# A change to a kernel

A Trainium2 kernel in raw Bass. Each change is traced through the code before it is run; then its result is given, and at the end why.

## The inputs

From the reference program:

~~~python
kernel_name = 'mk_metaformer_d2_conv_nchw512_r4_e0ccdc'
~~~

The reference program's inputs, by name, type and shape:

~~~text
x: float32 [16, 128, 24, 24]
L0_conv_codebook: float32 [1024]
L0_conv_bias: float32 [128]
L0_ffn_Wg: float32 [128, 8]
L0_ffn_W1: float32 [8, 128, 512]
L0_ffn_W2: float32 [8, 512, 128]
L1_conv_bias: float32 [128]
L1_conv_up_filter: float32 [12]
L1_conv_down_filter: float32 [12]
L1_ffn_router_w: float32 [128, 8]
L1_ffn_w1: float32 [8, 128, 256]
L1_ffn_w2: float32 [8, 256, 128]
L1_ffn_w3: float32 [8, 128, 256]
~~~

## The kernel

This version passes the check below. Parts that the changes do not touch are left out, as marked.

~~~python
from contextlib import ExitStack, contextmanager
import numpy as np
import concourse.bass as bass
from concourse import mybir
F32 = mybir.dt.float32
F32R = mybir.dt.float32r
BF16 = mybir.dt.bfloat16
I32 = mybir.dt.int32
U32 = mybir.dt.uint32
ALU = mybir.AluOpType
ACT = mybir.ActivationFunctionType
AX = mybir.AxisListType
P = 128
IMAGES, SIDE = 16, 24
PIXELS = SIDE * SIDE
TOKENS = IMAGES * PIXELS
TILES = TOKENS // P
EXPERTS = 8
FF = 512
BLOCKS = 2 * TILES + EXPERTS
TABLE = BLOCKS + 8
REGION = TOKENS + P
SPARE = TABLE - 2 * TILES
PAY = 132
DEST, WEIGHT = P, P + 1
NORM_STEPS, PICK_STEPS, PLACE_STEPS = 3, 5, 4
CGS, CIN = 5, 26
CP = CGS * SIDE
LAST_CIN = P - CIN * (CGS - 1)
LAST_P = (CGS - 1) * SIDE
TAPS, HALO = 7, 3
WPAD = SIDE + 2 * HALO
NW = SIDE * IMAGES
KLEN = TAPS * CP
WRING, NRING = 4, 3
ROWS = 5
TPX = ROWS * SIDE
QT = 5
IG = 4
IMAGE_GROUPS = IMAGES // IG
GROUPS = IMAGE_GROUPS * QT
NC = IG * P
CHOICES = 2 * IG
ANSWERS = GROUPS * TPX * CHOICES
FIR = 12
UP = 58
PAIRS = UP // 2
PPX = 2 * UP
N_UP = 2 * ROWS + 4
N_DOWN = 2 * ROWS
GAIN = float(np.sqrt(2.0))
@contextmanager
def stage_semaphores(nc, prefix):
    taken = []
    def named(name):
        taken.append(nc.alloc_semaphore(name=prefix + name))
        return taken[-1]
    yield named
    nc.clear_and_free_semaphores(taken)
    nc.all_engine_barrier()
def pixels(q):
    return (ROWS if q < QT - 1 else SIDE - ROWS * (QT - 1)) * SIDE
def tile_of(dram, ig, q):
    v = dram.rearrange("(n p) c -> p n c", p=PIXELS)
    return v[q * TPX:q * TPX + pixels(q), bass.ds(ig * IG, IG), :]
def need(eng, sem, value, beat=None):
    if isinstance(value, int) and value <= 0:
        return
    eng.wait_ge(sem, value)
    if beat is not None:
        eng.sem_inc(beat, 1)
def last_user(n, ring, turn):
    return n - ring if n >= ring else max(m for m in range(turn) if m % ring == n) - turn
def groups(eng, step, between=None):
    for q in range(QT):
        step(0, q)
    if between is not None:
        between()
    with eng.Fori(1, IMAGE_GROUPS) as ig:
        for q in range(QT):
            step(ig, q)
def before(ig, q):
    if q:
        return ig, q - 1
    return None if isinstance(ig, int) and ig == 0 else (ig - 1, QT - 1)
class Chain:
    def __init__(self, eng, sem, base=0):
        self.eng, self.sem, self.base, self.n = eng, sem, base, 0
    def after(self, ins, beat=None):
        ins.then_inc(self.sem, 1)
        self.n += 1
        need(self.eng, self.sem, self.base + self.n, beat)
def conv0_phase(nc, io, r, xs, x):
    with ExitStack() as ctx:
        sb = lambda n, s, d=F32: ctx.enter_context(nc.sbuf_tensor(n, s, d))
# ... lines 96 to 105 left out
        ps_stat = [ctx.enter_context(nc.psum_tensor(f"c0_ps{i}", [P, 512], F32)) for i in range(4)]
        ps = [ctx.enter_context(nc.psum_tensor(f"c0_acc{i}", [P, 512], F32)) for i in range(4)]
# ... lines 108 to 115 left out
        Q = NW // 4
# ... lines 117 to 155 left out
            def square(q):
                act.wait_ge(centred, q + 1)
                nc.scalar.activation(sq[0:CP, quarter(q), 0:LAST_CIN], cen[0:CP, quarter(q), 0:LAST_CIN], ACT.Square)
                nc.scalar.activation(sq[0:LAST_P, quarter(q), LAST_CIN:CIN], cen[0:LAST_P, quarter(q), LAST_CIN:CIN], ACT.Square
                                     ).then_inc(squared, 1)
            def high_w(i):
                act.wait_ge(w_in[i % WRING], 16 * (i // WRING + 1))
                if i >= 2:
                    act.wait_ge(acc_ready, i - 1)
                nc.scalar.activation(wh[0:CP, i % 2], wring[0:CP, i % WRING], ACT.Copy).then_inc(wh_ready, 1)
            def high_x(i):
                act.wait_ge(normed, i + 1)
                nc.scalar.activation(ph[0:CP, i % 2], nrm[0:CP, i % NRING], ACT.Copy).then_inc(ph_ready, 1)
            def scale_out(i):
                act.wait_ge(acc_ready, i + 1)
                acc = ps[i % 4][0:CP, 0:NW].rearrange("p (a b t) -> p a b t", b=2, t=IG)
                for odd in range(2):
                    ins = nc.scalar.activation(acc[:, :, odd, :], acc[:, :, odd, :], ACT.Identity, bias=bias[0:CP, i:i + 1],
                                               scale=osign[0:CP, (i + odd) % 2:(i + odd) % 2 + 1])
                ins.then_inc(scaled, 1)
# ... lines 176 to 195 left out
            def mean(q):
                pe.wait_ge(summed, q + 1)
                nc.tensor.matmul(ps_stat[q][0:CP, 0:Q], mean_w[0:CP], part[0:CP, quarter(q)], start=True, stop=True
                                 ).then_inc(mean_ready, 1)
            def variance(q):
                pe.wait_ge(var_summed, q + 1)
                nc.tensor.matmul(ps_stat[q][0:CP, Q:2 * Q], mean_w[0:CP], part[0:CP, quarter(q)], start=True, stop=True
                                 ).then_inc(var_ready, 1)
# ... lines 204 to 222 left out
            def add_up(q):
                dve.wait_ge(x_in[q], 16)
                nc.vector.tensor_reduce(part[0:CP, quarter(q)], x[0:CP, quarter(q), :], AX.X, ALU.add).then_inc(summed, 1)
            def centre(q):
                dve.wait_ge(mean_ready, q + 1)
                nc.vector.tensor_tensor(cen[0:CP, quarter(q), :], x[0:CP, quarter(q), :],
                                        ps_stat[q][0:CP, 0:Q].unsqueeze(2).to_broadcast([CP, Q, CIN]), ALU.subtract
                                        ).then_inc(centred, 1)
            def sum_squares(q):
                if q == 0:
                    dve.wait_ge(cleared, 1)
                dve.wait_ge(squared, q + 1)
                nc.vector.tensor_reduce(part[0:CP, quarter(q)], sq[0:CP, quarter(q), :], AX.X, ALU.add).then_inc(var_summed, 1)
            def add_eps(q):
                dve.wait_ge(var_ready, q + 1)
                return nc.vector.tensor_scalar(rstd[0:CP, quarter(q)], ps_stat[q][0:CP, Q:2 * Q], 1e-6, None, ALU.add)
            def low_w(i):
                dve.wait_ge(wh_ready, i + 1)
                nc.vector.tensor_tensor(wl[0:CP, i % 2], wring[0:CP, i % WRING], wh[0:CP, i % 2].bitcast(F32), ALU.subtract
                                        ).then_inc(w_free, 1)
            def low_x(i):
                dve.wait_ge(ph_ready, i + 1)
                nc.vector.tensor_tensor(pl[0:CP, i % 2], nrm[0:CP, i % NRING], ph[0:CP, i % 2].bitcast(F32), ALU.subtract
                                        ).then_inc(split_ready, 1)
            def add_out(i):
                dve.wait_ge(scaled, i + 1)
                nc.vector.tensor_tensor(x[0:CP, :, i], ps[i % 4][0:CP, 0:NW], x[0:CP, :, i], ALU.add).then_inc(acc_free, 1)
# ... lines 250 to 285 left out
class Routing:
    def __init__(self, nc, ctx):
        sb = lambda n, s, d=F32: ctx.enter_context(nc.sbuf_tensor(n, s, d))
        self.x = sb("x", [P, GROUPS, IG, P])
        self.ident = sb("ident", [P, P])
        self.before = sb("before", [P, P], BF16)
# ... lines 292 to 302 left out
class ExpertWeights:
    def __init__(self, nc, ctx, layer):
        sb = lambda n, d=F32: ctx.enter_context(nc.sbuf_tensor(f"{n}_{layer}", [P, EXPERTS * FF], d))
        self.w1h, self.w1l, self.w2 = sb("w1h", F32R), sb("w1l", F32R), sb("w2")
        self.w1f = self.w1l[:].bitcast(F32)
def weights_load(wt, eng, io, layer, w_in):
    k2 = FF // P if layer == 0 else FF // P // 2
    eng.dma_start(wt.w1f, io[f"w1_{layer}"].rearrange("p e f -> p (e f)")).then_inc(w_in, 16)
    eng.dma_start(wt.w2[:].rearrange("p (e k) -> p e k", e=EXPERTS)[:, :, 0:k2 * P],
                  io[f"w2_{layer}"].rearrange("p e c d -> p e (c d)")).then_inc(w_in, 16)
class Norm:
    def __init__(self, nc, ctx, sem, name, eps):
        sb = lambda n, s: ctx.enter_context(nc.sbuf_tensor(f"{name}_{n}", s, F32))
        self.nc, self.eps = nc, eps
        self.stats, self.mv = sb("stats", [P, IG, 6]), sb("mv", [P, IG, 2])
        self.rstd, self.shift = sb("rstd", [P, IG]), sb("shift", [P, IG])
        self.chain, self.beat = sem(f"{name}_chain"), sem(f"{name}_beat")
        self.var_ready, self.std_ready, self.shifted, self.act_beat, self.applied = (sem(f"{name}_{n}") for n in ("var", "std", "shift", "act_beat", "applied"))
def norm_measure(m, dve, ig, q, x):
    nc, px, g = m.nc, pixels(q), QT * ig + q
    ch = Chain(dve, m.chain, NORM_STEPS * g)
    for t in range(IG):
        ins = nc.vector.bn_stats(m.stats[0:px, t, :], x[:, t, :])
    ch.after(ins, m.beat)
    for t in range(IG):
        ins = nc.vector.bn_aggr(m.mv[0:px, t, :], m.stats[0:px, t, :])
    ch.after(ins)
    nc.vector.tensor_scalar(m.rstd[0:px], m.mv[0:px, :, 1], m.eps, None, ALU.add).then_inc(m.var_ready, 1)
def norm_root(m, act, ig, q):
    px = pixels(q)
    need(act, m.var_ready, QT * ig + q + 1)
    m.nc.scalar.activation(m.rstd[0:px], m.rstd[0:px], ACT.Sqrt).then_inc(m.std_ready, 1)
def norm_scale(m, dve, ig, q):
    nc, px, g = m.nc, pixels(q), QT * ig + q
    ch = Chain(dve, m.chain, NORM_STEPS * g + 2)
    need(dve, m.std_ready, g + 1)
    ch.after(nc.vector.reciprocal(m.rstd[0:px], m.rstd[0:px]))
def norm_apply(m, dve, ig, q, out, x):
    px = pixels(q)
    for t in range(IG):
        ins = m.nc.vector.tensor_scalar(out[:, t, :], x[:, t, :], m.mv[0:px, t, 0:1], m.rstd[0:px, t:t + 1],
                                           ALU.subtract, ALU.mult)
    ins.then_inc(m.applied, 1)
def norm_shift(m, dve, ig, q):
    px = pixels(q)
    m.nc.vector.scalar_tensor_tensor(m.shift[0:px], m.mv[0:px, :, 0], -1.0, m.rstd[0:px], ALU.mult, ALU.mult
                                     ).then_inc(m.shifted, 1)
def norm_apply_by_act(m, act, ig, q, out, x):
    px = pixels(q)
    need(act, m.shifted, QT * ig + q + 1, m.act_beat)
    for t in range(IG):
        ins = m.nc.scalar.activation(out[:, t, :], x[:, t, :], ACT.Identity, bias=m.shift[0:px, t:t + 1],
                                     scale=m.rstd[0:px, t:t + 1])
    ins.then_inc(m.applied, 1)
class Router:
    def __init__(self, nc, ctx, sem, r, layer, xs, passed=None):
        sb = lambda n, s, d=F32: ctx.enter_context(nc.sbuf_tensor(f"r{layer}_{n}", s, d))
        ps = lambda n: ctx.enter_context(nc.psum_tensor(f"r{layer}_ps_{n}", [P, 512], F32))
        self.nc, self.r, self.layer, self.xs = nc, r, layer, xs
        self.norm = Norm(nc, ctx, sem, f"ln{layer}", 1e-5)
        self.xn = sb("xn", [P, QT, 2, IG, PAY])
        self.xnt = sb("xnt", [P, IG, P])
# ... lines 365 to 382 left out
def route_clear(ro, pool):
    ro.nc.gpsimd.memset(ro.xn[:], 0.0).then_inc(ro.cleared, 1)
    ro.nc.gpsimd.memset(ro.earlier[:], 0.0).then_inc(ro.cleared, 1)
def route_dest(ro, dve, ig, q):
    px = pixels(q)
    if isinstance(ig, int) and ig == 0 and q == 0:
        dve.wait_ge(ro.cleared, 2)
    need(dve, ro.scattered[q], 16 * CHOICES * ig)
    ro.nc.vector.tensor_copy(
        ro.xn[0:px, q, :, :, DEST].bitcast(I32),
        ro.r.dest[0:px, bass.ds(QT * ig + q, 1), :].rearrange("p a (t k) -> p k (a t)", k=2))
def route_normalise(ro, dve, ig, q):
    px = pixels(q)
    route_dest(ro, dve, ig, q)
    norm_apply(ro.norm, dve, ig, q, ro.xn[0:px, q, 0, :, 0:P],
                    ro.r.x[0:px, bass.ds(QT * ig + q, 1)].rearrange("p a t c -> p (a t) c"))
def route_normalise_by_act(ro, act, ig, q):
    px = pixels(q)
    if isinstance(ig, int) and ig == 0 and q == 0:
        act.wait_ge(ro.cleared, 2)
    need(act, ro.scattered[q], 16 * CHOICES * ig)
    norm_apply_by_act(ro.norm, act, ig, q, ro.xn[0:px, q, 0, :, 0:P],
                      ro.r.x[0:px, bass.ds(QT * ig + q, 1)].rearrange("p a t c -> p (a t) c"))
def route_copy_rows(ro, act, ig, q):
    px = pixels(q)
    need(act, ro.norm.applied, QT * ig + q + 1)
    ro.nc.scalar.activation(ro.xn[0:px, q, 1, :, 0:P], ro.xn[0:px, q, 0, :, 0:P], ACT.Copy).then_inc(ro.xn_ready, 1)
def route_turn(ro, pe, ig, q):
    px, g = pixels(q), QT * ig + q
    need(pe, ro.norm.applied, g + 1)
    need(pe, ro.xnt_ready, g)
    for t in range(IG):
        ins = ro.nc.tensor.transpose(ro.ps_t[:, t * P:t * P + px], ro.xn[0:px, q, 0, t, 0:P], ro.r.ident[0:px, 0:px])
    ins.then_inc(ro.turned, 1)
def route_copy_turned(ro, act, ig, q):
    px, g = pixels(q), QT * ig + q
    need(act, ro.turned, g + 1)
    need(act, ro.logits_ready, g)
    ro.nc.scalar.activation(ro.xnt[:, :, 0:px], ro.ps_t[:].rearrange("p (t x) -> p t x", x=P)[:, :, 0:px], ACT.Copy
                              ).then_inc(ro.xnt_ready, 1)
def route_logits(ro, pe, ig, q):
    px, g = pixels(q), QT * ig + q
    need(pe, ro.xnt_ready, g + 1)
    need(pe, ro.picked_ready, g)
    for t in range(IG):
        ins = ro.nc.tensor.matmul(ro.ps_l[0:px, t * EXPERTS:(t + 1) * EXPERTS], ro.xnt[:, t, 0:px],
                                    ro.r.wg[:, ro.layer, :], start=True, stop=True)
    ins.then_inc(ro.logits_ready, 1)
def route_pick(ro, dve, ig, q):
    nc, px, g = ro.nc, pixels(q), QT * ig + q
    ch = Chain(dve, ro.chain, (PICK_STEPS + PLACE_STEPS) * g)
    need(dve, ro.logits_ready, g + 1, ro.dve_beat)
    cols = lambda t: ro.ps_l[0:px, t * EXPERTS:(t + 1) * EXPERTS]
    for t in range(IG):
        ins = nc.vector.max(ro.top[0:px, t, :], cols(t))
    ch.after(ins, ro.dve_beat)
    for t in range(IG):
        ins = nc.vector.max_index(ro.top_at[0:px, t, :], ro.top[0:px, t, :], cols(t))
    nc.vector.tensor_tensor(ro.gap[0:px], ro.top[0:px, :, 1], ro.top[0:px, :, 0], ALU.subtract).then_inc(ro.gap_ready, 1)
    ch.after(ins)
    ch.after(nc.vector.tensor_tensor(ro.onehot[0:px], ro.r.iota8[0:px].rearrange("p (t k) e -> p t k e", k=2),
                                     ro.top_at[0:px, :, 0:2].unsqueeze(3).to_broadcast([px, IG, 2, EXPERTS]), ALU.is_equal))
    ch.after(nc.vector.tensor_tensor(ro.picked[0:px], ro.onehot[0:px, :, 0, :], ro.onehot[0:px, :, 1, :], ALU.add))
    dve.sem_inc(ro.picked_ready, 1)
    nc.vector.tensor_reduce(ro.group_sum[0:px], ro.picked[0:px].rearrange("p t e -> p e t"), AX.X, ALU.add
                            ).then_inc(ro.chain, 1)
def route_exponent(ro, act, ig, q):
    px, g = pixels(q), QT * ig + q
    need(act, ro.gap_ready, g + 1)
    ro.nc.scalar.activation(ro.ex[0:px], ro.gap[0:px], ACT.Exp).then_inc(ro.exp_ready, 1)
def route_ranks(ro, pe, ig, q):
    nc, px, g = ro.nc, pixels(q), QT * ig + q
    need(pe, ro.picked_ready, g + 1)
    out = lambda t: ro.ps_rank[0:px, t * EXPERTS:IG * EXPERTS]
    nc.tensor.matmul(out(0), ro.r.before[0:px, 0:px], ro.picked[0:px].rearrange("p t e -> p (t e)"), start=True, stop=False)
    for t in range(IG - 1):
        nc.tensor.matmul(out(t + 1), ro.r.ones[0:px, 0:px],
                         ro.picked[0:px, t, :].unsqueeze(1).to_broadcast([px, IG - 1 - t, EXPERTS]), start=False, stop=False)
    nc.tensor.matmul(out(0), ro.r.ones[:, 0:px], ro.earlier[:].unsqueeze(1).to_broadcast([P, IG, EXPERTS]),
                     start=False, stop=True).then_inc(ro.rank_ready, 1)
def route_place(ro, dve, ig, q):
    nc, px, g = ro.nc, pixels(q), QT * ig + q
    ch = Chain(dve, ro.chain, (PICK_STEPS + PLACE_STEPS) * g + PICK_STEPS)
    need(dve, ro.exp_ready, g + 1)
    nc.vector.tensor_scalar(ro.den[0:px], ro.ex[0:px], 1.0, None, ALU.add)
    need(dve, ro.rank_ready, g + 1)
    need(dve, ro.chain, ch.base)
    nc.vector.tensor_tensor(ro.earlier[0:px], ro.earlier[0:px], ro.group_sum[0:px], ALU.add)
    ch.after(nc.vector.tensor_tensor(ro.rank[0:px], ro.ps_rank[0:px, 0:IG * EXPERTS], ro.r.region[0:px], ALU.add))
    nc.vector.reciprocal(ro.xn[0:px, q, 0, :, WEIGHT], ro.den[0:px])
    rank = ro.rank[0:px].rearrange("p (t e) -> p t e", e=EXPERTS).unsqueeze(2).to_broadcast([px, IG, 2, EXPERTS])
    ch.after(nc.vector.tensor_tensor(ro.prod[0:px], ro.onehot[0:px], rank, ALU.mult))
    nc.vector.tensor_tensor(ro.xn[0:px, q, 1, :, WEIGHT], ro.ex[0:px], ro.xn[0:px, q, 0, :, WEIGHT], ALU.mult)
    ch.after(nc.vector.tensor_reduce(ro.slot_f[0:px], ro.prod[0:px].rearrange("p t k e -> p (t k) e"), AX.X, ALU.add))
    need(dve, ro.scattered[q], 16 * CHOICES * ig)
    ch.after(nc.vector.tensor_copy(ro.slot[0:px, q], ro.slot_f[0:px]))
    dve.sem_inc(ro.slot_ready, 1)
def route_scatter(ro, pool, ig, q):
    px, g = pixels(q), QT * ig + q
    need(pool, ro.xn_ready, g + 1, ro.pool_beat)
    need(pool, ro.slot_ready, g + 1, ro.pool_beat)
    for t in range(IG):
        for k in range(2):
            c = 2 * t + k
            ro.nc.gpsimd.indirect_dma_start(ro.xs, bass.IndirectOffsetOnAxis(ap=ro.slot[0:px, q, c:c + 1], axis=0),
                                              ro.xn[0:px, q, k, t, :], None).then_inc(ro.scattered[q], 16)
def route_count_all(ro, pe):
    pe.wait_ge(ro.chain, (PICK_STEPS + PLACE_STEPS) * GROUPS)
    ro.nc.tensor.matmul(ro.ps_rank[:, 0:EXPERTS], ro.r.ones[:], ro.earlier[:], start=True, stop=True
                          ).then_inc(ro.counted, 1)
def route_make_table(ro, dve):
    nc, r = ro.nc, ro.r
    ch = Chain(dve, ro.chain, (PICK_STEPS + PLACE_STEPS) * GROUPS)
    dve.wait_ge(ro.counted, 1)
    ch.after(nc.vector.tensor_copy(ro.count[:], ro.ps_rank[:, 0:EXPERTS]))
    nc.vector.tensor_tensor(ro.tail_i[:], ro.count[0:1], r.region[0:1, 0:EXPERTS], ALU.add).then_inc(ro.tail_ready, 1)
    ch.after(nc.vector.tensor_scalar(ro.nblk_i[:], ro.count[:], float(P - 1), None, ALU.add))
    ch.after(nc.vector.tensor_scalar(ro.nblk_i[:], ro.nblk_i[:], 7, None, ALU.arith_shift_right))
    ch.after(nc.vector.tensor_copy(ro.nblk[:], ro.nblk_i[:]))
    ch.after(nc.vector.tensor_copy(ro.upto[:, 0:1], ro.nblk[:, 0:1]))
    for e in range(1, EXPERTS):
        ch.after(nc.vector.tensor_tensor(ro.upto[:, e:e + 1], ro.upto[:, e - 1:e], ro.nblk[:, e:e + 1], ALU.add))
    wide = lambda v: v[0:1, :].unsqueeze(1).to_broadcast([1, TABLE, EXPERTS])
    block_no = r.block_no[:].unsqueeze(2).to_broadcast([1, TABLE, EXPERTS])
    ch.after(nc.vector.tensor_tensor(ro.passed[:], block_no, wide(ro.upto), ALU.is_ge))
    t_e, t_prev, t_j, t_f = ro.t_e, ro.t_prev, ro.t_j, ro.t_f
    ch.after(nc.vector.tensor_reduce(t_e[:], ro.passed[:], AX.X, ALU.add))
    ch.after(nc.vector.tensor_tensor(ro.passed[:], ro.passed[:], wide(ro.nblk), ALU.mult))
    ch.after(nc.vector.tensor_reduce(t_prev[:], ro.passed[:], AX.X, ALU.add))
    ch.after(nc.vector.tensor_tensor(t_j[:], r.block_no[:], t_prev[:], ALU.subtract))
    ch.after(nc.vector.tensor_scalar(t_j[:], t_j[:], float(P), None, ALU.mult))
    ch.after(nc.vector.scalar_tensor_tensor(t_f[:], t_e[:], float(REGION), t_j[:], ALU.mult, ALU.add))
    nc.vector.tensor_copy(r.table[:, 0, :], t_f[:])
    ch.after(nc.vector.tensor_scalar(t_e[:], t_e[:], float(EXPERTS - 1), None, ALU.min))
    n, shift = TABLE, 1
    while shift < 8:
        n -= shift
        ch.after(nc.vector.scalar_tensor_tensor(t_e[:, 0:n], t_e[:, shift:shift + n], float(EXPERTS ** shift), t_e[:, 0:n],
                                                ALU.mult, ALU.add))
        shift *= 2
    nc.vector.tensor_copy(r.table[:, 1, 0:n], t_e[:, 0:n])
def route_store_tails(ro, sp):
    sp.wait_ge(ro.tail_ready, 1)
    for e in range(EXPERTS):
        end = sp.value_load(ro.tail_i[0:1, e:e + 1], min_val=0, max_val=EXPERTS * REGION - P)
        sp.dma_start(ro.xs[bass.ds(end, P), :], ro.r.blank[:, e, :]).then_inc(ro.tails, 16)
    sp.wait_ge(ro.tails, 16 * EXPERTS)
def route_finish(ro, pool):
    for q in range(QT):
        pool.wait_ge(ro.scattered[q], 16 * CHOICES * IMAGE_GROUPS)
def route0_phase(nc, io, r, wt, xs, c0_x, x1d):
    with ExitStack() as ctx:
        sem = ctx.enter_context(stage_semaphores(nc, "r0_"))
        ro = Router(nc, ctx, sem, r, 0, xs)
        fa, fb = (ctx.enter_context(nc.sbuf_tensor(n, [P, N_UP * PPX], F32)) for n in ("factor_a", "factor_b"))
        down_b = ctx.enter_context(nc.sbuf_tensor("down_b", [P, N_DOWN * TPX], F32))
# ... lines 539 to 541 left out
        def store_x(eng, ig):
            eng.dma_start(x1d[ig].rearrange("g h w t c -> (g h) (w t c)"),
                          c0_x[0:CP, ig * SIDE * IG:(ig + 1) * SIDE * IG, :].rearrange("p n c -> p (n c)")).then_inc(x_out[ig], 16)
        block = ctx.enter_context(nc.Block())
        LAST = (IMAGE_GROUPS - 1, QT - 1)
        @block.sync
        def _(sp):
            store_x(sp, 0)
            def load(ig, q):
                if q == 0:
                    sp.wait_ge(x_out[ig], 16)
                if ig:
                    sp.wait_ge(ro.norm.applied, QT * (ig - 1) + q + 1)
                for cg in range(CGS):
                    cw = CIN if cg < CGS - 1 else LAST_CIN
# ... lines 557 to 559 left out
            def load_weights():
                for dst, name in ((fa, "up_a"), (fb, "up_b"), (r.down, "down_a"), (down_b, "down_b")):
                    sp.dma_start(dst[:], io[name].rearrange("p m k -> p (m k)")).then_inc(factors_in, 16)
                weights_load(wt, sp, io, 0, w_in)
# ... lines 564 to 571 left out
        def _(act):
# ... lines 573 to 575 left out
            def step(ig, q):
                last = before(ig, q)
                norm_root(ro.norm, act, ig, q)
                if last:
                    route_exponent(ro, act, *last)
                route_copy_rows(ro, act, ig, q)
                route_copy_turned(ro, act, ig, q)
# ... lines 583 to 589 left out
        def _(pool):
            route_clear(ro, pool)
            groups(pool, lambda ig, q: route_scatter(ro, pool, ig, q))
            route_finish(ro, pool)
        @block.tensor
        def _(pe):
            def step(ig, q):
                last = before(ig, q)
                if last:
                    route_ranks(ro, pe, *last)
                route_turn(ro, pe, ig, q)
                route_logits(ro, pe, ig, q)
# ... lines 602 to 605 left out
        def _(dve):
            def step(ig, q):
                last = before(ig, q)
                need(dve, x_in[q], 16 * CGS * (ig + 1), ro.norm.beat)
                norm_measure(ro.norm, dve, ig, q, r.x[0:pixels(q), bass.ds(QT * ig + q, 1)].rearrange("p a t c -> p (a t) c"))
                if last:
                    route_pick(ro, dve, *last)
                norm_scale(ro.norm, dve, ig, q)
                route_normalise(ro, dve, ig, q)
                if last:
                    route_place(ro, dve, *last)
# ... lines 617 to 627 left out
def expert_phase(nc, r, wt, layer, xs, ys):
    chunks = FF // P if layer == 0 else FF // P // 2
    HID = chunks * P
    with ExitStack() as ctx:
        sb = lambda n, s, d=F32: ctx.enter_context(nc.sbuf_tensor(f"e{layer}_{n}", s, d))
        sem = ctx.enter_context(stage_semaphores(nc, f"e{layer}_"))
        ps = lambda n: [ctx.enter_context(nc.psum_tensor(f"e{layer}_ps_{n}{i}", [P, 512], F32)) for i in range(2)]
        U, AHEAD = 8, 7
# ... lines 636 to 647 left out
        STEPS = BLOCKS // U
        def steps(eng, step):
            for s in range(U):
                step(0, s, True)
            with eng.Fori(1, STEPS) as it:
                for s in range(U):
                    step(it, s, False)
# ... lines 655 to 657 left out
            def load(b, slot, again):
                start = row(b)
                if again:
                    sp.wait_ge(x_split, b - U + 1)
                sp.dma_start(xg[:, slot, :], xs[bass.ds(start, P), :]).then_inc(x_in[slot], 16)
            for s in range(AHEAD):
                load(s, s, False)
            def step(it, s, first):
                b = U * it + s
                load(b + AHEAD, (s + AHEAD) % U, not first or s + AHEAD >= U)
# ... lines 668 to 671 left out
        def _(pool):
            def step(it, s, first):
                pool.wait_ge(y_ready, U * it + s + 1)
                pool.sem_inc(pool_beat, 1)
                nc.gpsimd.indirect_dma_start(ys, bass.IndirectOffsetOnAxis(ap=dest[:, s:s + 1], axis=0),
                                             y[:, s, :], None).then_inc(stored[s], 16)
            steps(pool, step)
            for s in range(U):
                pool.wait_ge(stored[s], 16 * STEPS)
        @block.tensor
        def _(pe):
            def experts_from(b):
                return pe.value_load(r.table[0:1, 1, bass.ds(b, 1)], min_val=0, max_val=EXPERTS ** 8 - 1)
            def weights_of(experts, n):
                return ((experts >> (3 * n)) & (EXPERTS - 1)) * FF
            def turn_x(b, s, turn_no, early):
                pe.wait_ge(x_in[s % U], 16 * (turn_no + 1))
                if not early:
                    pe.wait_ge(x_split, b - 1)
                nc.tensor.transpose(ps_x[s % 2][:, 0:P], xg[:, s % U, 0:P], r.ident[:]).then_inc(x_turned, 1)
# ... lines 692 to 700 left out
            def turn_h(b, s, early):
                pe.wait_ge(hid_ready, b + 1)
                if not early:
                    pe.wait_ge(ht_ready, b - 1)
                for c in range(chunks):
                    ins = nc.tensor.transpose(ps_ht[s % 2][:, c * P:(c + 1) * P], h[:, s % 2, c * P:(c + 1) * P], r.ident[:])
                ins.then_inc(h_turned, 1)
            def second_product(b, s, w, early):
                pe.wait_ge(ht_ready, b + 1)
                if not early:
                    pe.wait_ge(y_ready, b - 1)
                for c in range(chunks):
                    ins = nc.tensor.matmul(ps_y[s % 2][:, 0:P], ht[:, s % 2, c * P:(c + 1) * P],
                                           wt.w2[:, bass.ds(w + c * P, P)], start=c == 0, stop=c == chunks - 1)
                ins.then_inc(y_done, 1)
# ... lines 716 to 724 left out
            def step(it, s, first):
                b = U * it + s
                turn_h(b, s, first and s < 2)
                turn_x(b + 3, s + 3, it + (1 if s + 3 >= U else 0), False)
                if s == 0:
                    begin = 1 if first else 0
                    experts = experts_from(0 if first else b - 1)
                    for n in range(8):
                        w[begin + n] = weights_of(experts, n)
                if not (first and s == 0):
                    second_product(b - 1, s - 1, w[s], first and s < 3)
                first_product(b + 2, s + 2, w[s + 3], False)
                if s == 3:
                    begin = 9 if first else 8
                    experts = experts_from(8 if first else b + 4)
                    for n in range(begin, U + 3):
                        w[n] = weights_of(experts, n - begin)
            steps(pe, step)
            second_product(BLOCKS - 1, U - 1, w[U], False)
        @block.scalar
        def _(act):
            def activate(b, s, early):
                act.wait_ge(h_ready, b + 1)
                i = s % 2
                if layer:
                    if not early:
                        act.wait_ge(hid_ready, b - 1)
                    nc.scalar.activation(gate[:, i, :], ps_h[i][:, 0:HID], ACT.Silu).then_inc(gated, 1)
                else:
                    if not early:
                        act.wait_ge(h_turned, b - 1)
                    nc.scalar.activation(h[:, i, :], ps_h[i][:], ACT.Silu).then_inc(hid_ready, 1)
            def answer(b, s):
                act.wait_ge(y_done, b + 1)
                nc.scalar.activation(y[:, s % U, :], ps_y[s % 2][:, 0:P], ACT.Copy,
                                     scale=weight[:, s % U:s % U + 1]).then_inc(y_ready, 1)
            activate(0, 0, True)
            activate(1, 1, True)
            def step(it, s, first):
                b = U * it + s
                if not (first and s == 0):
                    answer(b - 1, s - 1)
                activate(b + 2, s + 2, False)
            steps(act, step)
            answer(BLOCKS - 1, U - 1)
        @block.vector
        def _(dve):
            def split(b, s, turn_no, early):
                dve.wait_ge(x_turned, b + 1)
                if not early:
                    dve.wait_ge(h_ready, b - 1)
                i, slot = s % 2, s % U
                if not isinstance(turn_no, int) or turn_no:
                    dve.wait_ge(stored[slot], 16 * turn_no)
                nc.vector.tensor_copy(dest[:, slot:slot + 1], xg[:, slot, DEST:DEST + 1].bitcast(I32))
                nc.vector.tensor_copy(weight[:, slot:slot + 1], xg[:, slot, WEIGHT:WEIGHT + 1])
                nc.vector.tensor_copy(xh[:, i, :], ps_x[i][:, 0:P]).then_inc(hi_done, 1)
                dve.wait_ge(hi_done, b + 1)
                nc.vector.tensor_tensor(xl[:, i, :], ps_x[i][:, 0:P], xh[:, i, :].bitcast(F32), ALU.subtract
                                        ).then_inc(x_split, 1)
            def gate_product(b, s, early):
                dve.wait_ge(gated, b + 1)
                if not early:
                    dve.wait_ge(h_turned, b - 1)
                i = s % 2
                nc.vector.tensor_tensor(h[:, i, :], gate[:, i, :], ps_h[i][:, HID:2 * HID], ALU.mult
                                        ).then_inc(hid_ready, 1)
            split(0, 0, 0, True)
            split(1, 1, 0, True)
            split(2, 2, 0, False)
            if layer:
                gate_product(0, 0, True)
            def step(it, s, first):
                b = U * it + s
                dve.wait_ge(h_turned, b + 1)
                if not (first and s < 2):
                    dve.wait_ge(y_done, b - 1)
                nc.vector.tensor_copy(ht[:, s % 2, :], ps_ht[s % 2][:, 0:HID]).then_inc(ht_ready, 1)
                if layer:
                    gate_product(b + 1, s + 1, first and s == 0)
                split(b + 3, s + 3, it + (s + 3) // U, False)
            steps(dve, step)
            if layer:
                gate_product(BLOCKS + 1, U + 1, False)
class Answers:
    def __init__(self, nc, ctx, sem, r, ys, ring):
        self.nc, self.r, self.ring = nc, r, ring
        self.places = ys[0:ANSWERS].rearrange("(g p n) c -> p g (n c)", p=TPX, n=CHOICES)
        self.y = ctx.enter_context(nc.sbuf_tensor(f"answers_{ring}", [P, ring, IG, 2, P], F32))
        self.y_in = [sem(f"y_in{i}") for i in range(ring)]
        self.half, self.added, self.beat = sem("half"), sem("added"), sem("add_beat")
def answers_load(an, sp, ig, q):
    px, s = pixels(q), q % an.ring
    need(sp, an.added, QT * ig + last_user(q, an.ring, QT) + 1)
    sp.dma_start(an.y[0:px, s].rearrange("p t k c -> p (t k c)"),
                 an.places[0:px, bass.ds(QT * ig + q, 1), :].rearrange("p a n -> p (a n)")).then_inc(an.y_in[s], 16)
def answers_add(an, eng, vector, ig, q):
    px, s, g = pixels(q), q % an.ring, QT * ig + q
    per_turn = len(range(s, QT, an.ring))
    x = an.r.x[0:px, bass.ds(g, 1)].rearrange("p a t c -> p (a t) c")
    need(eng, an.y_in[s], 16 * (per_turn * ig + q // an.ring + 1), an.beat)
    vector.tensor_tensor(x, x, an.y[0:px, s, :, 0, :], ALU.add).then_inc(an.half, 1)
    need(eng, an.half, g + 1, an.beat)
    vector.tensor_tensor(x, x, an.y[0:px, s, :, 1, :], ALU.add).then_inc(an.added, 1)
def conv1_phase(nc, io, r, wt, xs, ys):
    with ExitStack() as ctx:
        sb = lambda n, s, d=F32: ctx.enter_context(nc.sbuf_tensor(f"c1_{n}", s, d))
        sem = ctx.enter_context(stage_semaphores(nc, "c1_"))
        an = Answers(nc, ctx, sem, r, ys, 2)
        lnc = Norm(nc, ctx, sem, "lnc", 1e-6)
        R, ARING = 10, 3
        BATCHES = (PAIRS + 1) // 2
        batch_of = lambda b: range(2 * b, min(2 * b + 2, PAIRS))
        xf = sb("xf", [P, 2, NC])
        xh, xl = sb("xh", [P, QT, NC], F32R), sb("xl", [P, QT, NC], F32R)
        a, c = sb("a", [P, ARING, 2, NC]), sb("c", [P, R, NC])
        passed = a[0:1].rearrange("p b t n -> p (b t n)")[:, 0:TABLE * EXPERTS].rearrange("p (t e) -> p t e", e=EXPERTS)
        ro = Router(nc, ctx, sem, r, 1, xs, passed=passed)
        ps_y = [ctx.enter_context(nc.psum_tensor(f"c1_py{i}", [P, 512], F32)) for i in range(2)]
        ps_z = [ctx.enter_context(nc.psum_tensor(f"c1_pz{i}", [P, 512], F32)) for i in range(3)]
        (xf_clear, bias_in, bias_high, bias_split, xh_ready, xl_ready, y_raw, y_copied, y_leaky, y_clip, down_done,
         z_added, w_in, w_split) = (
            sem(n) for n in ("xf_clear", "bias_in", "bias_high", "bias_split", "xh", "xl", "y_raw", "y_copied", "y_leaky", "y_clip",
                             "down_done", "z_added", "w_in", "w_split"))
        AHEAD = 7
        LAG = 8
        up_w = lambda m: slice(m * PPX, (m + 1) * PPX)
        last_pair = lambda q: min(ROWS * q + 2 * ROWS - 1, PAIRS - 1)
        MEASURE, ROOT, SCALE, HIGH, SPLIT = ([ROWS * q - n for q in range(QT)] for n in (8, 6, 5, 4, 3))
        DOWN = [last_pair(q) + LAG for q in range(QT)]
        after = lambda n: [s + n for s in DOWN]
        block = ctx.enter_context(nc.Block())
        def due(it, n, steps):
            found = [(it - s // PAIRS, q) for q, s in enumerate(steps) if s % PAIRS == n]
            return [(ig, q) for ig, q in found if not isinstance(ig, int) or 0 <= ig < IMAGE_GROUPS]
        def pair(it, n):
            ig, p = it + n // PAIRS, n % PAIRS
            return [(ig, p)] if not isinstance(ig, int) or 0 <= ig < IMAGE_GROUPS else []
        def turns(eng, step):
            def turn(it):
                for n in range(PAIRS):
                    step(it, n)
            turn(-1)
            turn(0)
            with eng.Fori(1, IMAGE_GROUPS - 1) as it:
                turn(it)
            turn(IMAGE_GROUPS - 1)
            turn(IMAGE_GROUPS)
        @block.sync
        def _(sp):
            sp.wait_ge(xf_clear, 1)
            for i in range(2):
                sp.dma_start(xf[TPX:TPX + 1, i], io["bias1"]).then_inc(bias_in, 16)
            for q in range(2):
                answers_load(an, sp, 0, q)
            weights_load(wt, sp, io, 1, w_in)
            for q in range(2, QT):
                answers_load(an, sp, 0, q)
            with sp.Fori(1, IMAGE_GROUPS) as ig:
                for q in range(QT):
                    answers_load(an, sp, ig, q)
            route_store_tails(ro, sp)
        @block.gpsimd
        def _(pool):
            nc.gpsimd.memset(xf[:], 0.0).then_inc(xf_clear, 1)
            def add(ig, q):
                if not isinstance(ig, int) or ig < IMAGE_GROUPS:
                    answers_add(an, pool, nc.gpsimd, ig, q)
            def turn(ig):
                for q in range(QT):
                    add(ig + (q + AHEAD) // QT, (q + AHEAD) % QT)
                    route_scatter(ro, pool, ig, q)
            for n in range(AHEAD):
                add(n // QT, n % QT)
            route_clear(ro, pool)
            turn(0)
            with pool.Fori(1, IMAGE_GROUPS - 2) as ig:
                turn(ig)
            turn(IMAGE_GROUPS - 2)
            turn(IMAGE_GROUPS - 1)
            route_finish(ro, pool)
        @block.tensor
        def _(pe):
            def three(out, wcols, k, mv_h, mv_l, start, stop):
                for n, (w, v) in enumerate(((r.gl, mv_h), (r.gh, mv_l), (r.gh, mv_h))):
                    ins = nc.tensor.matmul(out, w[0:k, wcols], v, start=start and n == 0, stop=stop and n == 2)
                return ins
            def up(ig, p):
                t, rho = divmod(p, ROWS)
                if rho == 0 and t < QT:
                    need(pe, xl_ready, QT * ig + t + 1)
                need(pe, y_copied, PAIRS * ig + last_user(p, 2, PAIRS) + 1)
                parts = []
                if t >= 1:
                    parts.append((2 * ROWS + rho, TPX + 1, t - 1) if t == QT else (rho, TPX, t - 1))
                if t < QT:
                    parts.append((ROWS + rho, TPX + 1, t))
                for j, (m, k, q) in enumerate(parts):
                    ins = three(ps_y[p % 2][0:PPX, :], up_w(m), k, xh[0:k, q, :], xl[0:k, q, :], j == 0, j == len(parts) - 1)
                ins.then_inc(y_raw, 1)
            def down(ig, p):
                need(pe, y_clip, BATCHES * ig + p // 2 + 1)
                t, rho = divmod(p, ROWS)
                for q, m in ((t - 1, ROWS + rho), (t, rho)):
                    if not 0 <= q < QT:
                        continue
                    rows = pixels(q)
                    if p == ROWS * q:
                        need(pe, z_added, QT * ig + last_user(q, 3, QT) + 1)
                    ins = nc.tensor.matmul(ps_z[q % 3][0:rows, :], r.down[0:PPX, m * TPX:m * TPX + rows], c[0:PPX, p % R, :],
                                           start=p == ROWS * q, stop=p == last_pair(q))
                ins.then_inc(down_done, 1)
            def step(it, n):
                for ig, p in pair(it, n):
                    up(ig, p)
                for ig, q in due(it, n, after(7)):
                    route_logits(ro, pe, ig, q)
                for ig, q in due(it, n, after(9)):
                    route_ranks(ro, pe, ig, q)
                for ig, p in pair(it, n - LAG):
                    down(ig, p)
                for ig, q in due(it, n, after(4)):
                    route_turn(ro, pe, ig, q)
            pe.wait_ge(bias_split, 1)
            turns(pe, step)
            route_count_all(ro, pe)
        @block.scalar
        def _(act):
            act.wait_ge(bias_in, 32)
            for q in range(QT):
                ins = nc.scalar.activation(xh[:, q], xf[:, 0], ACT.Copy)
            ins.then_inc(bias_high, 1)
            def normalise(ig, q):
                px = pixels(q)
                need(act, xl_ready, QT * ig + last_user(q, 2, QT) + 1)
                if isinstance(ig, int) and ig == 0 and q < 2:
                    act.wait_ge(bias_split, 1)
                x = r.x[0:px, bass.ds(QT * ig + q, 1)].rearrange("p a t c -> p (a t) c")
                norm_apply_by_act(lnc, act, ig, q, xf[0:px, q % 2].rearrange("p (t c) -> p t c", c=P), x)
            def high_x(ig, q):
                px = pixels(q)
                need(act, lnc.applied, QT * ig + q + 1)
                need(act, y_raw, PAIRS * (ig - 1) + last_pair(q) + 1)
                nc.scalar.activation(xh[0:px, q], xf[0:px, q % 2], ACT.Copy).then_inc(xh_ready, 1)
            def copy_y(ig, p):
                need(act, y_raw, PAIRS * ig + p + 1)
                need(act, y_leaky, BATCHES * ig + last_user(p // 2, ARING, BATCHES) + 1)
                nc.scalar.activation(a[0:PPX, p // 2 % ARING, p % 2, :], ps_y[p % 2][0:PPX, :], ACT.Copy).then_inc(y_copied, 1)
            def step(it, n):
                for ig, p in pair(it, n):
                    copy_y(ig, p)
                for ig, q in due(it, n, HIGH):
                    high_x(ig, q)
                for ig, q in due(it, n, ROOT):
                    norm_root(lnc, act, ig, q)
                for ig, q in due(it, n, after(2)):
                    norm_root(ro.norm, act, ig, q)
                for ig, q in due(it, n, after(4)):
                    route_copy_rows(ro, act, ig, q)
                for ig, q in due(it, n, after(5)):
                    route_copy_turned(ro, act, ig, q)
                for ig, q in due(it, n, SCALE):
                    normalise(ig, q)
                for ig, q in due(it, n, after(3)):
                    route_normalise_by_act(ro, act, ig, q)
                for ig, q in due(it, n, after(8)):
                    route_exponent(ro, act, ig, q)
            turns(act, step)
            act.wait_ge(w_in, 32)
            nc.scalar.activation(wt.w1h[:], wt.w1f, ACT.Copy).then_inc(w_split, 1)
        @block.vector
        def _(dve):
            dve.wait_ge(bias_high, 1)
            for q in range(QT):
                ins = nc.vector.tensor_tensor(xl[:, q], xf[:, 0], xh[:, q].bitcast(F32), ALU.subtract)
            ins.then_inc(bias_split, 1)
            def measure(ig, q):
                g = QT * ig + q
                need(dve, an.added, g + 1, lnc.beat)
                norm_measure(lnc, dve, ig, q, r.x[0:pixels(q), bass.ds(g, 1)].rearrange("p a t c -> p (a t) c"))
            def low_x(ig, q):
                px = pixels(q)
                need(dve, xh_ready, QT * ig + q + 1)
                nc.vector.tensor_tensor(xl[0:px, q], xf[0:px, q % 2], xh[0:px, q].bitcast(F32), ALU.subtract
                                        ).then_inc(xl_ready, 1)
            def leaky(ig, b):
                i, clamp, ps = BATCHES * ig + b, 256.0 / GAIN, batch_of(b)
                need(dve, y_copied, PAIRS * ig + ps[-1] + 1)
                need(dve, down_done, PAIRS * ig + max(last_user(p, R, PAIRS) for p in ps) + 1)
                out = c[0:PPX, ps[0] % R:ps[0] % R + len(ps), :]
                raw = a[0:PPX, b % ARING, 0:len(ps), :]
                nc.vector.scalar_tensor_tensor(out, raw, 0.2, raw, ALU.mult, ALU.max).then_inc(y_leaky, 1)
                need(dve, y_leaky, i + 1)
                nc.vector.tensor_scalar(out, out, clamp, -clamp, ALU.min, ALU.max).then_inc(y_clip, 1)
            def sum_z(ig, q):
                px, g = pixels(q), QT * ig + q
                need(dve, down_done, PAIRS * ig + last_pair(q) + 1)
                x = r.x[0:px, bass.ds(g, 1)].rearrange("p a t c -> p (a t c)")
                nc.vector.scalar_tensor_tensor(x, ps_z[q % 3][0:px, :], GAIN, x, ALU.mult, ALU.add).then_inc(z_added, 1)
                need(dve, z_added, g + 1, ro.norm.beat)
                norm_measure(ro.norm, dve, ig, q, r.x[0:px, bass.ds(g, 1)].rearrange("p a t c -> p (a t) c"))
            def step(it, n):
                for ig, p in pair(it, n):
                    if p == batch_of(p // 2)[-1]:
                        leaky(ig, p // 2)
                for ig, q in due(it, n, SCALE):
                    norm_scale(lnc, dve, ig, q)
                    norm_shift(lnc, dve, ig, q)
                for ig, q in due(it, n, after(3)):
                    norm_scale(ro.norm, dve, ig, q)
                    norm_shift(ro.norm, dve, ig, q)
                    route_dest(ro, dve, ig, q)
                for ig, q in due(it, n, SPLIT):
                    low_x(ig, q)
                for ig, q in due(it, n, MEASURE):
                    measure(ig, q)
                for ig, q in due(it, n, after(1)):
                    sum_z(ig, q)
                for ig, q in due(it, n, after(7)):
                    route_pick(ro, dve, ig, q)
                for ig, q in due(it, n, after(9)):
                    route_place(ro, dve, ig, q)
            turns(dve, step)
            route_make_table(ro, dve)
            dve.wait_ge(w_split, 1)
            nc.vector.tensor_tensor(wt.w1l[:], wt.w1f, wt.w1h[:].bitcast(F32), ALU.subtract)
def combine_phase(nc, r, ys, out):
    with ExitStack() as ctx:
        sem = ctx.enter_context(stage_semaphores(nc, "m_"))
        an = Answers(nc, ctx, sem, r, ys, QT)
        stored = sem("stored")
        block = ctx.enter_context(nc.Block())
        @block.sync
        def _(sp):
            groups(sp, lambda ig, q: answers_load(an, sp, ig, q))
        @block.vector
        def _(dve):
            groups(dve, lambda ig, q: answers_add(an, dve, nc.vector, ig, q))
        @block.scalar
        def _(act):
            def store(ig, q):
                need(act, an.added, QT * ig + q + 1)
                act.dma_start(tile_of(out, ig, q), r.x[0:pixels(q), bass.ds(QT * ig + q, 1)].rearrange("p a t c -> p (a t) c")
                              ).then_inc(stored, 16)
            groups(act, store)
            act.wait_ge(stored, 16 * GROUPS)
def host_layouts(a):
    f32 = np.float32
    x = np.asarray(a["x"])
    io = {}
    xp = np.zeros((IMAGES, CGS * CIN, SIDE, SIDE), f32)
    xp[:, :P] = x
    io["xh"] = xp.reshape(IMAGE_GROUPS, IG, CGS, CIN, SIDE, SIDE).transpose(2, 4, 0, 5, 1, 3).reshape(CP, NW, CIN)
    c = np.arange(P).reshape(P, 1, 1)
    kh, kw = np.arange(TAPS).reshape(1, TAPS, 1), np.arange(TAPS).reshape(1, 1, TAPS)
    idx = (c * 1337 + kh * 7919 + kw * 2971 + 3 * 104729) % 1024
    taps = np.zeros((CGS * CIN, TAPS, TAPS), f32)
    taps[:P] = np.asarray(a["L0_conv_codebook"])[idx]
    taps = taps.reshape(CGS, CIN, TAPS, TAPS)
    w0 = np.zeros((CIN, CGS, SIDE, TAPS, CGS, SIDE), f32)
    for ho in range(SIDE):
        for hi in range(max(0, ho - HALO), min(SIDE, ho + HALO + 1)):
            for g in range(CGS):
                w0[:, g, hi, :, g, ho] = taps[g, :, hi - ho + HALO, :]
    io["w0"] = w0.reshape(CIN, CP, KLEN)
    b = np.zeros((CGS * CIN,), f32)
    b[:P] = np.asarray(a["L0_conv_bias"])
    io["bias0"] = np.ascontiguousarray(np.broadcast_to(b.reshape(CGS, 1, CIN), (CGS, SIDE, CIN))).reshape(CP, CIN)
    row = np.arange(CP) % SIDE
    io["mean_w"] = (row[:, None] == row[None, :]).astype(f32) / f32(P)
    col = np.arange(NW) // IG % SIDE
    io["check"] = (1.0 - 2.0 * ((row[:, None] + col) % 2)).astype(f32)
    sgn = 1.0 - 2.0 * (row % 2)
    io["osign"] = np.stack([-sgn, sgn], 1).astype(f32)
    io["wg0"] = np.asarray(a["L0_ffn_Wg"])
    io["wg1"] = np.asarray(a["L1_ffn_router_w"])
    io["w1_0"] = np.asarray(a["L0_ffn_W1"]).transpose(1, 0, 2)
    io["w2_0"] = np.asarray(a["L0_ffn_W2"]).reshape(EXPERTS, 4, P, P).transpose(2, 0, 1, 3)
    io["w1_1"] = np.concatenate([np.asarray(a["L1_ffn_w1"]), np.asarray(a["L1_ffn_w3"])], 2).transpose(1, 0, 2)
    io["w2_1"] = np.asarray(a["L1_ffn_w2"]).reshape(EXPERTS, 2, P, P).transpose(2, 0, 1, 3)
    p = np.arange(P)
    io["ident"] = np.eye(P, dtype=f32)
    io["before"] = (p[:, None] < p[None, :]).astype(f32)
    io["iota8"] = np.broadcast_to(np.arange(EXPERTS, dtype=f32), (P, IG, 2, EXPERTS)).reshape(P, CHOICES * EXPERTS)
    io["region"] = np.broadcast_to(np.arange(EXPERTS, dtype=f32) * REGION, (P, IG, EXPERTS)).reshape(P, IG * EXPERTS)
    io["block_no"] = np.arange(TABLE, dtype=f32).reshape(1, TABLE)
    io["dest"] = (np.arange(GROUPS)[:, None] * TPX * CHOICES + p[:, None, None] * CHOICES + np.arange(CHOICES)).astype(np.int32)
    blank = np.zeros((EXPERTS + SPARE, P, PAY), np.int32)
    blank[:, :, DEST] = ANSWERS + np.arange((EXPERTS + SPARE) * P).reshape(EXPERTS + SPARE, P)
    io["blank"] = blank[:EXPERTS].transpose(1, 0, 2).reshape(P, EXPERTS * PAY).view(np.float32)
    io["blank_rows"] = blank[EXPERTS:].reshape(SPARE * P, PAY).view(np.float32)
    fu, fd = np.asarray(a["L1_conv_up_filter"]), np.asarray(a["L1_conv_down_filter"])
    h, w = np.arange(P) // SIDE, np.arange(P) % SIDE
    e, j = np.arange(PPX) // UP, np.arange(PPX) % UP
    pix = (np.arange(P) < TPX)[:, None]
    fa, fb = np.zeros((P, N_UP, PPX), f32), np.zeros((P, N_UP, PPX), f32)
    mats = [(s, r, s == 1) for s in range(2) for r in range(ROWS)] + [(0, r, True) for r in range(4)]
    for m, (s, r, with_bias) in enumerate(mats):
        d = (ROWS if s == 0 else 0) + r - h[:, None]
        kr, kc = 2 * d + e[None, :], j[None, :] - 2 * w[:, None]
        fa[:, m] = np.where(pix & (kr >= 0) & (kr < FIR), fu[np.clip(kr, 0, FIR - 1)], 0)
        fb[:, m] = np.where(pix & (kc >= 0) & (kc < FIR), fu[np.clip(kc, 0, FIR - 1)], 0)
        if with_bias:
            fa[TPX, m], fb[TPX, m] = 1.0, 0.25
    io["up_a"], io["up_b"] = fa, fb
    e, j = np.arange(P) // UP, np.arange(P) % UP
    h, w = np.arange(TPX) // SIDE, np.arange(TPX) % SIDE
    pix = (np.arange(P) < PPX)[:, None]
    fa, fb = np.zeros((P, N_DOWN, TPX), f32), np.zeros((P, N_DOWN, TPX), f32)
    for m in range(N_DOWN):
        kr, kc = 2 * (m - h[None, :]) + e[:, None], j[:, None] - 2 * w[None, :]
        fa[:, m] = np.where(pix & (kr >= 0) & (kr < FIR), fd[np.clip(FIR - 1 - kr, 0, FIR - 1)], 0)
        fb[:, m] = np.where(pix & (kc >= 0) & (kc < FIR), fd[np.clip(FIR - 1 - kc, 0, FIR - 1)], 0)
    io["down_a"], io["down_b"] = fa, fb
    io["bias1"] = np.ascontiguousarray(np.broadcast_to(np.asarray(a["L1_conv_bias"]), (1, IG, P))).reshape(1, NC)
    return {k: np.ascontiguousarray(v) for k, v in io.items()}
def metaformer(nc, io, out):
    dram = lambda n, rows, cols: nc.dram_tensor(n, (rows, cols), F32).ap()
    x1 = nc.dram_tensor("x1", (IMAGE_GROUPS, CGS, SIDE, SIDE, IG, CIN), F32).ap()
    xs, ys = dram("routed", EXPERTS * REGION + SPARE * P, PAY), dram("answers", ANSWERS + (EXPERTS + SPARE) * P, P)
    with ExitStack() as ctx:
        r = Routing(nc, ctx)
        with ExitStack() as inner:
            x = inner.enter_context(nc.sbuf_tensor("c0_x", [P, NW, CIN], F32))
            conv0_phase(nc, io, r, xs, x)
            wt = ExpertWeights(nc, inner, 0)
            route0_phase(nc, io, r, wt, xs, x, x1)
            expert_phase(nc, r, wt, 0, xs, ys)
        with ExitStack() as inner:
            wt = ExpertWeights(nc, inner, 1)
            conv1_phase(nc, io, r, wt, xs, ys)
            expert_phase(nc, r, wt, 1, xs, ys)
        combine_phase(nc, r, ys, out)
def kernel(**inputs):
    import concourse.bacc as bacc
    from concourse.bass_utils import run_bass_kernel_spmd
    nc = bacc.Bacc("TRN2", target_bir_lowering=False, num_devices=1)
    arrays = {f"in_{k}": v for k, v in host_layouts(inputs).items()}
    io = {k[3:]: nc.dram_tensor(k, v.shape, mybir.dt.from_np(v.dtype), kind="ExternalInput").ap() for k, v in arrays.items()}
    out = nc.dram_tensor("out", (TOKENS, P), F32, kind="ExternalOutput").ap()
    metaformer(nc, io, out)
    got = run_bass_kernel_spmd(nc, [arrays], core_ids=[0]).results[0]["out"]
    return got.reshape(IMAGES, SIDE, SIDE, P).transpose(0, 3, 1, 2)
~~~

## The check

Each version is built for the chip and then run in the instruction-level simulator with its race detector on. The run must end, and the outputs must be finite and agree with the reference within bounds. A version can fail by a data race, a semaphore race, a deadlock, NaN or inf, wrong values, a read of memory that it has not written, or a refusal by the build. The simulator fills memory that was never written with NaN and refuses most reads of bytes that still belong to an earlier tile. The race detector takes semaphore waits and drains, with what follows from them, as order. Queue order serves between TensorE's matmuls and transposes, except in the row-tile case below; on another engine it does not order a compute instruction's write after an earlier compute instruction's read, whatever the distance. It also counts as data races, when nothing orders them, two engines on one PSUM bank and 32-partition quadrant, reads included; two matmuls from different row tiles of one tiling mode into one bank and quadrant; and two Pool instructions in which different Q7 cores both read or both write the same 16 partitions, the cores being counted from each operand's start partition. A wait on an engine's compute instruction covers its earlier compute instructions. Most reads of SBUF or PSUM bytes last written under another tensor's name are refused, padding included.

## Change 1, to the kernel above

~~~diff
--- before.py
+++ after.py
@@ -937,13 +937,13 @@
             def step(it, n):
                 for ig, p in pair(it, n):
                     up(ig, p)
-                for ig, q in due(it, n, after(7)):
+                for ig, q in due(it, n, after(8)):
                     route_logits(ro, pe, ig, q)
-                for ig, q in due(it, n, after(9)):
+                for ig, q in due(it, n, after(10)):
                     route_ranks(ro, pe, ig, q)
                 for ig, p in pair(it, n - LAG):
                     down(ig, p)
-                for ig, q in due(it, n, after(4)):
+                for ig, q in due(it, n, after(5)):
                     route_turn(ro, pe, ig, q)
             pe.wait_ge(bias_split, 1)
             turns(pe, step)
@@ -981,13 +981,13 @@
                     norm_root(ro.norm, act, ig, q)
                 for ig, q in due(it, n, after(4)):
                     route_copy_rows(ro, act, ig, q)
-                for ig, q in due(it, n, after(5)):
+                for ig, q in due(it, n, after(6)):
                     route_copy_turned(ro, act, ig, q)
                 for ig, q in due(it, n, SCALE):
                     normalise(ig, q)
                 for ig, q in due(it, n, after(3)):
                     route_normalise_by_act(ro, act, ig, q)
-                for ig, q in due(it, n, after(8)):
+                for ig, q in due(it, n, after(9)):
                     route_exponent(ro, act, ig, q)
             turns(act, step)
             act.wait_ge(w_in, 32)
@@ -1022,6 +1022,7 @@
                 x = r.x[0:px, bass.ds(g, 1)].rearrange("p a t c -> p (a t c)")
                 nc.vector.scalar_tensor_tensor(x, ps_z[q % 3][0:px, :], GAIN, x, ALU.mult, ALU.add).then_inc(z_added, 1)
                 need(dve, z_added, g + 1, ro.norm.beat)
+                need(dve, ro.norm.applied, g, ro.norm.beat)
                 norm_measure(ro.norm, dve, ig, q, r.x[0:px, bass.ds(g, 1)].rearrange("p a t c -> p (a t) c"))
             def step(it, n):
                 for ig, p in pair(it, n):
@@ -1040,9 +1041,9 @@
                     measure(ig, q)
                 for ig, q in due(it, n, after(1)):
                     sum_z(ig, q)
-                for ig, q in due(it, n, after(7)):
+                for ig, q in due(it, n, after(8)):
                     route_pick(ro, dve, ig, q)
-                for ig, q in due(it, n, after(9)):
+                for ig, q in due(it, n, after(10)):
                     route_place(ro, dve, ig, q)
             turns(dve, step)
             route_make_table(ro, dve)
~~~

### Trace

1. The hunks, in order.
 - PE `step`: `route_logits` moves from `after(7)` to `after(8)`, `route_ranks` from 9 to 10, `route_turn` from 4 to 5. These touch `ps_l`, `ps_rank`, `ps_t`.
 - ACT `step`: `route_copy_turned` moves from 5 to 6 and `route_exponent` from 8 to 9 (`xnt`, `ex`).
 - DVE `sum_z`: adds `need(dve, ro.norm.applied, g, ro.norm.beat)` before `norm_measure`.
 - DVE `step`: `route_pick` moves from 7 to 8, `route_place` from 9 to 10.

2. Schedule numbers. `last_pair` gives 9, 14, 19, 24, 28, so `DOWN` is 17, 22, 27, 32, 36 and the next image group begins at 46. Gaps between groups are 5, 5, 5, 4, 10. Does any stage fall off the end? The largest step is 36+10 = 46, below 58, so `s // PAIRS` is at most 1. `turn(IMAGE_GROUPS)` with it = 4 runs ig = 3 at n = 17. The residues of `after(10)` are 27, 3, 8, 13, 17, all distinct. Every call still happens once.

3. PE, first hunk, with offsets relative to `DOWN[q]`. Turn at 5 needs `applied` from ACT at 3. Copy-turned at 6 needs `turned` from 5. Logits at 8 need `xnt_ready` from 6. Pick at 8 needs logits from PE at 8, whose earlier work in that step is only `up`, which needs `y_copied` from earlier copies. Exponent at 9 needs `gap_ready` from 8; ranks at 10 need `picked_ready` from 8; place at 10 needs both. No edge points backward.

4. Reuse across the shortest gap, 4. The next turn is at 9, after copy-turned at 6, and `need(pe, ro.xnt_ready, g)` guards `ps_t`. The next copy-turned is at 10, after logits at 8, under `need(act, ro.logits_ready, g)`. The next logits are at 12, under `need(pe, ro.picked_ready, g)`; both DVE readers of `ps_l` precede that increment behind chain waits. The next ranks are at 14 and wait for the next pick at 12, which DVE issues after place at 10 and after its chain waits; hence `ps_rank` and `earlier` are free. The chain bases assume place g before pick g+1: 10 before 12 holds.

5. Pick and place scratch. `gap` is rewritten at 12, after place at 10 waited on `exp_ready`. `ex` is rewritten at 13, behind the new `gap_ready`, issued after place's chain closed over the last read of `ex`. `den`, `rank`, `prod` and `onehot` lie behind the same chain waits.

6. What order did the old turn at 4 supply? With gap 5, `down` at step 5 followed the turn, so `down_done` carried `applied` to DVE before the next `norm_measure`. Now `down` at step 5 precedes the turn at step 5, and that path is lost. ACT reads `m.rstd` and `m.shift` in `norm_apply_by_act`; DVE rewrites `rstd` at the end of `norm_measure`. The added wait asks for g completions, meaning groups 0 to g-1 are applied, and its increment sits on the last activation. The state is therefore free.

7. Can the added wait hang? At g = 0 the integer case returns at once. At (0,4) DVE is at step 37 and waits for 4 completions, the fourth issued by ACT at step 35 after DVE's `norm_shift` at 35. For a middle trip, (1,0) has g = 5 at step 47 and needs (0,4) from step 39. The last, g = 19, needs 19. ACT up to these steps waits on nothing from DVE's later steps. Only ACT increments `applied` here, and group g cannot be applied early, so no other increment meets the wait.

8. DVE's own reuse of `mv`: `norm_shift` reads it, and the next `bn_aggr` writes it. The next `bn_stats` is followed by `ch.after(ins, m.beat)`, a wait on a later DVE instruction, which covers the read.

9. Pool. `measure` of group g needs `added`, which lies behind scatter g-8. For (ig,3) that is (ig-1,0), placed at 29ig-2, before measurement at 29ig+7. For (ig,0) it is (ig-2,2), at 29ig-21 against 29ig-8. The later place leaves slack.

10. `xn` for (ig+1,q): the rewrite waits for `scattered[q]`, which follows `slot_ready`, which follows `rank_ready`, a PE increment issued after that group's transposes. These close both the scatter and the transpose reads. The tail is safe too: `route_count_all` waits for 9*20 chain steps, and `passed` over `a` is written only after the final `leaky` and many chain waits.

11. Weighing: `Router.__init__` is partly left out, but no new buffer is added. The riskiest access is the `rstd` rewrite against ACT's scale read, closed by `need(dve, ro.norm.applied, g, ro.norm.beat)`. No cycle and no unordered pair was found, so the forecast is a pass.

Verdict before the run: it passes the check (chance of passing: 90 in 100).

### Result

The version passed the check. It also gave the right result on a Trainium2 chip.

## Why change 1 passed

A near version failed with a data race:

~~~text
RaceCondition: Single-core race (core 0)
WRITE(ln1_rstd) without proper synchronization with prior op READ(ln1_rstd) which is Activation instruction #904, but this WRITE is only synchronized with Activation instructions through #903.
Prior Instruction I-8115 : ACT Activation out=[dt.float32@r1_xn_set+3168:[[5280, 120], [1, 128]]] in=[dt.float32@x_set+9216:[[10240, 120], [1, 128]], dt.float32@ln1_shift_set:[[4, 120], [1, 1]], dt.float32@ln1_rstd_set:[[4, 120], [1, 1]], 0] func=ActivationFunctionType.Identity 
[cut]
~~~

From that version to this one:

~~~diff
--- before.py
+++ after.py
@@ -1023,4 +1023,5 @@
                 nc.vector.scalar_tensor_tensor(x, ps_z[q % 3][0:px, :], GAIN, x, ALU.mult, ALU.add).then_inc(z_added, 1)
                 need(dve, z_added, g + 1, ro.norm.beat)
+                need(dve, ro.norm.applied, g, ro.norm.beat)
                 norm_measure(ro.norm, dve, ig, q, r.x[0:px, bass.ds(g, 1)].rearrange("p a t c -> p (a t) c"))
             def step(it, n):
~~~

The exposed access is the DVE rewrite of `m.rstd` in `norm_measure` against ACT's `scale=m.rstd[0:px, t:t + 1]`. The added `need(dve, ro.norm.applied, g, ro.norm.beat)` orders it: `applied` is incremented on the last of the four activations, and a wait on an instruction covers its earlier ones (rule of the check).

The near version lacks only that line. Its message names ACT #904, reading x at offset 9216 = 18*512, so group 18, image 0 of the four, with cover through #903. The write is likely the `tensor_scalar` to `m.rstd` for group 19. ACT normalises group 18 at step 32+3 = 35; DVE measures group 19 at 36+1 = 37.

In the kernel before change 1, group 17's exponent sat at 27+8 = 35, behind that normalise in ACT's step, and its place at 36 waited on `exp_ready`. The change moves them to 36 and 37, and `route_place` follows `sum_z` within a step, so the cover comes too late.

Before the drain, `leaky` supplies order through `y_copied`: ACT's copies at 36 follow the normalise. In the last image group pairs end at step 28. Group 17 is still covered: group 16's exponent at 31, waited on at 32, precedes `sum_z` at 33.

The trace in hindsight. The forecast was right. Step 6 decided it, by finding the `rstd` rewrite against ACT's read and closing it with the added wait. Step 6 is incomplete, though: its "With gap 5, down at step 5 followed the turn" is a true path, but the reported pair, group 18 before 19, has gap 4. There `down` at step 36 already preceded the old turn at 36, so the cover came from `exp_ready` through the earlier place. Step 7's counts (4 at step 37, 5 at 47, 19 last) and step 9's offsets recount correctly. The run settles step 7's hang question. Only step 11 mentions left-out lines, and it rests on no guess about them.

To carry over. When pipeline stages are shifted by a step, check each scratch buffer's cross-engine rewrite at the shortest gap and in the drain, where other stages' waits that ordered it by accident have ended or moved behind the write.
